# A change to a kernel

A Trainium2 kernel in raw Bass. Each change is traced through the code before it is run; then its result is given, and at the end why.

## The inputs

From the reference program:

~~~python
kernel_name = 'mk_vit_tower_d1_tok_img1024_r4_8afc2c'
~~~

The reference program's inputs, by name, type and shape:

~~~text
x: float32 [64, 3, 96, 96]
L0_tok_ln1_w: float32 [768]
L0_tok_ln1_b: float32 [768]
L0_tok_lin_w: float32 [768, 256]
L0_tok_lin_b: float32 [256]
L0_tok_ln2_w: float32 [256]
L0_tok_ln2_b: float32 [256]
L0_tok_pos_embedding: float32 [1, 37, 256]
L0_tok_cls_token: float32 [1, 1, 256]
L0_attn_Wq: float32 [256, 256]
L0_attn_bq: float32 [256]
L0_attn_Wk: float32 [256, 256]
L0_attn_bk: float32 [256]
L0_attn_Wv: float32 [256, 256]
L0_attn_bv: float32 [256]
L0_attn_Wo: float32 [256, 256]
L0_attn_bo: float32 [256]
L0_ffn_Wg: float32 [256, 1024]
L0_ffn_bg: float32 [1024]
L0_ffn_Wu: float32 [256, 1024]
L0_ffn_bu: float32 [1024]
L0_ffn_Wd: float32 [1024, 256]
L0_ffn_bd: float32 [256]
L0_ffn_Wq: float32 [256, 512]
L0_ffn_keys: float32 [4, 64, 2, 64]
L0_ffn_down_embed: float32 [1024, 256]
L0_ffn_up_embed: float32 [1024, 256]
~~~

## The kernel

This version passes the check below. Parts that the changes do not touch are left out, as marked.

~~~python
from contextlib import ExitStack
import concourse.bass as bass
from concourse import mybir
F32 = mybir.dt.float32
F32R = mybir.dt.float32r
BF16 = mybir.dt.bfloat16
ALU = mybir.AluOpType
ACT = mybir.ActivationFunctionType
AX = mybir.AxisListType.X
B, CH, IMG, P = 64, 3, 96, 16
NP_ = (IMG // P) ** 2
S = NP_ + 1
PD = P * P * CH
D = 256
H, DK = 16, 16
G = 3
R = G * S
C = R + 1
NA = -(-B // G)
KP = PD // 128
KG = 2
KD = D // 128
HC = H // KD
HB = H // 4
QR = 32
# ... lines 26 to 32 left out
PW = 2 * 128
PH, NK, RET = 4, 64, 64
# ... lines 35 to 39 left out
def late(t, n):
    return not isinstance(t, int) or t >= n
def steps(engine, body, n, ahead, behind):
    first = -ahead
# ... lines 44 to 53 left out
def tile_at(j, u, k):
    q = u + k
    return 2 * j + q, j + q // 2, q % 2
def vit_tower(nc, I, out, h1_dram):
    with ExitStack() as ctx:
        def sb(name, shape, dt=F32):
            return ctx.enter_context(nc.sbuf_tensor(name, shape, dt))
        def sem(name):
# ... lines 62 to 69 stand in the diff
        eps = sb("eps", [128, 1])
        mhalf = sb("mhalf", [128, 1])
# ... lines 72 to 76 left out
        simw_hi = sb("simw_hi", [128, KD, 2 * PH * NK], F32R)
        simw_lo = sb("simw_lo", [128, KD, 2 * PH * NK], F32R)
        h1 = sb("h1", [C, 2, D])
        w_lin = sem("w_lin")
        w_a = sem("w_a")
        w_sim = sem("w_sim")
        w_b = sem("w_b")
        w_b2 = sem("w_b2")
        w_b3 = sem("w_b3")
        const_f = sem("const_f")
# ... lines 87 to 105 stand in the diff
        wide_lo = sem("wide_lo")
        simw_ps = sem("simw_ps")
# ... lines 108 to 120 left out
        grid = sb("grid", [128, PH, T8, T8])
        best = sb("best", [128, PH, T8])
        rel = sb("rel", [128, PH, T8])
        neg_m = sb("neg_m", [128, PH])
        neg_lse = sb("neg_lse", [128, PH])
        with ExitStack() as cp:
            def sp_(name, shape, dt=F32):
# ... lines 128 to 139 stand in the diff
        wu_lo = sb("wu_lo", [128, KD, F], F32R)
        wg_hi = sb("wg_hi", [128, KD, F], F32R)
# ... lines 142 to 144 left out
        ps_x = ps("ps_x", [128, 512])
        ps_yl = ps("ps_yl", [128, 2, 512])
        ps_y = ps_yl[:, 0, :]
        ps_l = ps_yl[:, 1, :]
        ps_o = ps("ps_o", [128, 512])
        ps_s = ps("ps_s", [128, 4, 512])
        ps_m, ps_e, ps_out = ps_x, ps_yl, ps_o
# ... lines 152 to 163 left out
        def by_feature(pe, ps, w_hi, w_lo, c):
            p, half = c // 2, c % 2
            w = width(p)
            for i in range(HM):
                m = half * HM + i
                cols = slice(m * 128, (m + 1) * 128)
                dst = ps[:, i // 2, (i % 2) * PW:(i % 2) * PW + w]
# ... lines 171 to 201 left out
        def similarities(pe, t):
            p, cols = t // 2, slice(t % 2 * 128, t % 2 * 128 + 128)
# ... lines 204 to 215 left out
        def round_hfT(act, p):
# ... lines 217 to 221 left out
            act.activation(hfT_hi[:, p % 2, :, 0:w], by_k(ps_m, w), ACT.Copy).then_inc(q["hi_ready"], 1)
        def split_hfT(dve, p):
            w = width(p)
            dve.wait_ge(q["hi_ready"], p + 1)
            dve.tensor_tensor(hfT_lo[:, p % 2, :, 0:w], by_k(ps_m, w), hfT_hi[:, p % 2, :, 0:w],
                              ALU.subtract).then_inc(q["lo_ready"], 1)
        def copy_sims(act, t):
            act.wait_ge(q["sim_ps"], t + 1)
            if t >= 2:
                act.wait_ge(q["pair_ready"], PH * (t - 1))
            act.activation(sims[:, t % 2, :, :, :].rearrange("p a b c -> p (a b c)"), ps_m[:, :],
                           ACT.Copy).then_inc(q["sims_ready"], 1)
# ... lines 234 to 243 left out
        def scale_shift_f(pool, t):
# ... lines 245 to 250 left out
            pool.tensor_tensor(neg_mean[:, :], mvf[:, v, 0:1], minus_one[:, :], ALU.mult).then_inc(q["negmean_ready"], 1)
            pool.tensor_tensor(vef[:, :], mvf[:, v, 1:2], eps[:, :], ALU.add).then_inc(q["vef_ready"], 1)
# ... lines 253 to 256 left out
            pool.tensor_tensor(shift[:, v:v + 1], neg_mean[:, :], rstdf[:, v:v + 1],
                               ALU.mult).then_inc(q["shift_ready"], 1)
# ... lines 259 to 270 left out
        def top_pairs(dve, t):
            dve.wait_ge(q["top_ready"], t + 1)
            dve.tensor_tensor(grid[:, :, :, :],
                              top[:, 0, :, :].unsqueeze(3).to_broadcast([128, PH, T8, T8]),
                              top[:, 1, :, :].unsqueeze(2).to_broadcast([128, PH, T8, T8]),
                              ALU.add).then_inc(q["grid_ready"], 1)
# ... lines 277 to 281 left out
        def relative(dve, t):
            dve.wait_ge(q["best_ready"], t + 1)
            dve.tensor_scalar(neg_m[:, :], best[:, :, 0], -1.0, None, ALU.mult).then_inc(q["negm_ready"], 1)
            dve.tensor_tensor(rel[:, :, :], best[:, :, :],
                              best[:, :, 0:1].to_broadcast([128, PH, T8]),
                              ALU.subtract).then_inc(q["rel_ready"], 1)
        with ExitStack() as ca:
            def sa(name, shape, dt=F32):
                return ca.enter_context(nc.sbuf_tensor(name, shape, dt))
# ... lines 291 to 296 stand in the diff
            wq = sa("wq", [128, KD, D])
            wk = sa("wk", [128, KD, D])
            wv = sa("wv", [128, KD, D])
            wo = sa("wo", [128, KD, D])
            bv = sa("bv", [C, D])
            bo = sa("bo", [C, D])
            mask_b = sa("mask_b", [128, 2 * C + 2 * HB * C], BF16)
            simw = sa("simw", [128, KD, 2 * PH * NK])
# ... lines 305 to 315 left out
            mv1 = sa("mv1", [C, 2, 2])
# ... lines 317 to 319 left out
            rstd = sa("rstd", [C, 3, 2])
# ... lines 321 to 344 left out
            mv2_ready = sem("mv2_ready")
            st3_ready = sem("st3_ready")
# ... lines 347 to 352 stand in the diff
            xT_ready = sem("xT_ready")
            lin_ps = sem("lin_ps")
            y_ready = sem("y_ready")
# ... lines 356 to 368 left out
            mask_zero = sem("mask_zero")
# ... lines 370 to 377 left out
            rden_ready = sem("rden_ready")
            oT_ready = sem("oT_ready")
# ... lines 380 to 409 stand in the diff
            def _(sp):
                def load_x(t, j, u):
                    if late(t, 2):
                        sp.wait_ge(st1_ready, t - 1)
                    sp.dma_start(xin[:, u, :], I["x"][t, :, :]).then_inc(x_loaded[u], 16)
                def load_xT(t, j, u):
                    if late(t, 2):
                        sp.wait_ge(xT_ready, t - 1)
                    sp.dma_start(xT[:, u, :, :], I["xT"][t, :, :, :]).then_inc(xT_loaded[u], 16)
                def store(t, j, u):
                    sp.wait_ge(h1_ready, t + 1)
                    if isinstance(t, int) and t == NA - 1:
                        new = B - (NA - 1) * G
                        sp.dma_start(h1_dram[(B - new) * S:B * S, :],
                                     h1[R - new * S:R, u, :]).then_inc(h1_stored[u], 16)
                    else:
                        sp.dma_start(h1_dram[bass.ds(t * R, R), :], h1[0:R, u, :]).then_inc(h1_stored[u], 16)
                def body(j, u, has):
# ... lines 428 to 432 left out
                    if has(3) and not has(4):
                        for v in (0, 1):
                            sp.wait_ge(h1_stored[v], 16 * (3 - v))
                        for v in range(4):
                            sp.dma_start(hx[:, v, :], h1_dram[v * 128:(v + 1) * 128, :]).then_inc(h_loaded[v], 16)
# ... lines 438 to 455 stand in the diff
                for r in range(H // HB):
                    sp.dma_start(diag[C:C + 4, r * HB:(r + 1) * HB, :],
                                 mask_b[0:4, 2 * C + HB * C:2 * C + 2 * HB * C]
                                 .rearrange("p (a b) -> p a b", a=HB)).then_inc(mask_moved, 16)
                sp.wait_ge(const_c, 1)
                sp.dma_start(sum_lhs[C:C + 4, :], mask_b[0:4, C:2 * C]).then_inc(mask_moved, 16)
                load_x(3, 1, 1)
                load_xT(3, 1, 1)
                for dst, src in loads_b:
                    sp.dma_start(dst, src).then_inc(w_b2, 16)
                steps(sp, body, NA, 4, 1)
# ... lines 467 to 476 stand in the diff
                pool.memset(minus_one[:, :], -1.0).then_inc(const_f, 1)
                pool.wait_ge(const_f, 3)
                def make_rstd(k, t, var, dst, done):
                    if late(t, 1):
                        pool.wait_ge(done, t)
                    pool.tensor_tensor(ve[:, k, :], var, eps[0:C, :], ALU.add).then_inc(ve_ready[k], 1)
                    pool.wait_ge(ve_ready[k], t + 1)
                    pool.tensor_tensor(dst, ve[:, k, :], mhalf[0:C, :], ALU.pow).then_inc(done, 1)
                def rstd_x(t, j, u):
                    pool.wait_ge(mv1_ready, t + 1)
# ... lines 487 to 492 stand in the diff
                        pool.wait_ge(h_ready, t - 1)
                    make_rstd(1, t, mv2[:, u, 1:2], rstd[:, 1, u:u + 1], rstd2_ready)
                def scale_shift_h(t, j, u):
                    pool.wait_ge(mv3_ready, t + 1)
                    if late(t, 1):
                        pool.wait_ge(hn_ready, t)
                        pool.wait_ge(shift3_ready, t)
                    pool.tensor_tensor(neg_mu3[:, :], mv3[:, u, 0:1], minus_one[0:C, :],
                                       ALU.mult).then_inc(negmu3_ready, 1)
# ... lines 502 to 504 left out
                    pool.tensor_tensor(shift3[:, u:u + 1], neg_mu3[:, :], rstd[:, 2, u:u + 1],
                                       ALU.mult).then_inc(shift3_ready, 1)
                def residual_base(t, j, u):
                    if not late(t, 1):
                        pool.wait_ge(w_a, n_loads_a)
# ... lines 510 to 512 left out
                    pool.tensor_tensor(hb[:, u, :], h[:, u, :], bo[:, :], ALU.add).then_inc(hb_ready, 1)
                def diagonals(t, b):
                    heads = slice(b * HB, (b + 1) * HB)
                    pool.wait_ge(max_ready, 4 * t + b + 1)
                    pool.tensor_tensor(diag[0:C, heads, :],
                                       nident[:, :].unsqueeze(1).to_broadcast([C, HB, C]),
                                       mx[:, heads].unsqueeze(2).to_broadcast([C, HB, C]),
                                       ALU.mult).then_inc(diag_ready, 1)
# ... lines 521 to 540 left out
            def _(dve):
# ... lines 542 to 545 left out
                    dve.memset(ones_eo[:, e, e * DK:(e + 1) * DK], 1.0).then_inc(heads_ready, 1)
                def fold_gain():
# ... lines 548 to 564 stand in the diff
                    dve.tensor_tensor(bq_even_odd[:, :, :], bq[:, :].unsqueeze(2).to_broadcast([128, KD, 2]),
                                      parity[:, :].unsqueeze(1).to_broadcast([128, KD, 2]),
# ... lines 567 to 575 stand in the diff
                    dve.tensor_tensor(pos_add[:, :], pos_add[:, :], pos[:, :], ALU.add).then_inc(pos_ready, 1)
# ... lines 577 to 581 left out
                def normaliser(t, j, u):
                    dve.wait_ge(pv_ps, t + 1)
                    dve.reciprocal(rden[:, :, :],
                                   ps_o[:, KD * C:2 * KD * C].rearrange("p (k c) -> p k c", k=KD)).then_inc(rden_ready, 1)
                def normalise(t, j, u):
                    dve.wait_ge(rden_ready, t + 1)
                    dve.tensor_tensor(oT[:, :, :], ps_o[:, 0:KD * C].rearrange("p (k c) -> p k c", k=KD),
                                      rden[:, :, :], ALU.mult).then_inc(oT_ready, 1)
# ... lines 590 to 597 left out
                def residual(t, j, u):
                    dve.wait_ge(wo_ps, t + 1)
                    dve.wait_ge(hb_ready, t + 1)
                    if late(t, 2):
# ... lines 602 to 604 left out
                    dve.tensor_tensor(h1[:, u, :], ps_o[0:C, 0:D], hb[:, u, :], ALU.add).then_inc(h1_ready, 1)
                def stats1(t, j, u):
                    dve.wait_ge(x_loaded[u], 16 * (j + 1))
# ... lines 608 to 619 stand in the diff
                    dve.wait_ge(xT_hi_ready, t + 1)
                    if late(t, 1):
                        dve.wait_ge(lin_ps, t)
                    if not isinstance(t, int):
                        dve.wait_ge(st3_ready, t)
                    dve.tensor_tensor(xT_lo[:, :, :], xT[:, u, :, :], xT_hi[:, :, :],
                                      ALU.subtract).then_inc(xT_ready, 1)
                def weigh(t, j, u):
# ... lines 628 to 630 left out
                    dve.scalar_tensor_tensor(yw[:, :], y[:, :], mv2[:, u, 0:1], ln2_w[:, :],
                                             ALU.subtract, ALU.mult).then_inc(yw_ready, 1)
                def tokens(t, j, u):
# ... lines 634 to 638 left out
                    dve.scalar_tensor_tensor(h[:, u, :], yw[:, :], rstd[:, 1, u:u + 1], pos_add[:, :],
                                             ALU.mult, ALU.add).then_inc(h_ready, 1)
                    dve.wait_ge(h_ready, t + 1)
                    dve.bn_stats(st3[:, u, :], h[:, u, :]).then_inc(st3_ready, 1)
                def values(t, j, u):
                    dve.wait_ge(v_ps, t + 1)
                    dve.tensor_tensor(v_eo[:, u, :, :].rearrange("p h (e d) -> p h e d", e=2)[:, :, :, 0:DK],
                                      ps_l[0:C, 0:D].rearrange("p (h e d) -> p h e d", e=2, d=DK),
                                      bv[:, :].rearrange("p (h e d) -> p h e d", e=2, d=DK),
                                      ALU.add).then_inc(v_ready, 1)
                def low_simw():
                    dve.wait_ge(simw_hi_ready, 1)
                    dve.tensor_tensor(simw_lo[:, :, :], simw[:, :, :], simw_hi[:, :, :],
                                      ALU.subtract).then_inc(simw_ready, 1)
                def low_wide(n, lo, w, hi):
                    dve.wait_ge(wide_hi, n + 1)
                    dve.tensor_tensor(lo[:, :, :], w[:, :, :], hi[:, :, :], ALU.subtract).then_inc(wide_lo, 1)
                def body(j, u, has):
# ... lines 657 to 669 stand in the diff
                        split_hfT(dve, 0)
                    if has(-1):
                        normaliser(*tile_at(j, u, -1))
                        normalise(*tile_at(j, u, -1))
# ... lines 674 to 681 stand in the diff
                        values(*tile_at(j, u, 1))
# ... lines 683 to 704 left out
            def _(act):
                def norm3(t, j, u):
                    act.wait_ge(shift3_ready, t + 1)
                    act.activation(hn[:, :], h[:, u, :], ACT.Identity, bias=shift3[:, u:u + 1],
                                   scale=rstd[:, 2, u:u + 1]).then_inc(hn_ready, 1)
                def round_xT(t, j, u):
                    act.wait_ge(xT_loaded[u], 16 * (j + 1))
                    if late(t, 1):
                        act.wait_ge(lin_ps, t)
# ... lines 714 to 722 stand in the diff
                def round_simw():
                    act.wait_ge(simw_ps, 1)
                    act.activation(simw[:, :, :], ps_s[:, 0:KD, :], ACT.Copy)
                    act.activation(simw_hi[:, :, :], ps_s[:, 0:KD, :], ACT.Copy).then_inc(simw_hi_ready, 1)
                def copy_hnT(t, j, u):
                    act.wait_ge(hnT_ps, t + 1)
                    act.activation(hnT[:, :, :], ps_y[:, 0:KD * C].rearrange("p (k c) -> p k c", k=KD),
                                   ACT.Copy).then_inc(hnT_ready, 1)
                def copy_k(t, j, u):
                    if not late(t, 1):
                        act.wait_ge(w_a, n_loads_a)
# ... lines 734 to 746 left out
                def copy_q(t, j, u):
                    act.wait_ge(q_ps, t + 1)
                    for c in range(KD):
                        for e in range(2):
                            i = act.activation(q_eo[:, c, e, :], ps_y[:, c * C:(c + 1) * C], ACT.Identity,
                                               bias=bq_even_odd[:, c, e:e + 1], scale=parity[:, e:e + 1])
                    i.then_inc(q_ready, 1)
                def body(j, u, has):
                    if has(1):
                        norm3(*tile_at(j, u, 1))
                    if has(3):
# ... lines 758 to 763 stand in the diff
                        copy_k(*tile_at(j, u, 1))
# ... lines 765 to 776 left out
                    if has(1) and not has(2):
# ... lines 778 to 814 stand in the diff
                    if late(t, 1):
                        pe.wait_ge(p_ready, t)
                    for c in range(KD):
                        for e in range(2):
                            for r in range(NQ):
                                s = 2 * c + e
                                pe.matmul(ps_s[0:C, r, s * C:(s + 1) * C], q_eo[r * QR:(r + 1) * QR, c, e, :],
# ... lines 822 to 831 left out
                def scores(t, j, u):
                    for c in range(KD):
                        for r in range(NQ):
                            if c == 0:
                                pe.wait_ge(max_ready, 4 * t + r + 1)
                            pe.matmul(ps_s[0:C, r, 2 * c * C:2 * (c + 1) * C], kT[r * QR:(r + 1) * QR, c, :],
                                      q_eo[r * QR:(r + 1) * QR, c, :, :], start=c == 0, stop=False)
                def transpose_hn(t, j, u):
                    pe.wait_ge(hn_ready, t + 1)
                    if late(t, 1):
                        pe.wait_ge(q_ready, t)
                    for k in range(KD):
# ... lines 844 to 849 stand in the diff
                                  start=False, stop=True).then_inc(st_ps, 1)
                def project_v(t, j, u, late_y):
                    pe.wait_ge(hnT_ready, t + 1)
                    if not late(t, 1):
                        pe.wait_ge(w_a, n_loads_a)
                    pe.wait_ge(y_ready, late_y)
# ... lines 856 to 864 left out
                def project_q(t, j, u):
                    for m in range(KD):
                        for k in range(KD):
                            i = pe.matmul(ps_y[:, m * C:(m + 1) * C], wq[:, k, m * 128:(m + 1) * 128], hnT[:, k, :],
                                          start=k == 0, stop=k == KD - 1)
# ... lines 870 to 879 stand in the diff
                    if late(t, 2):
                        pe.wait_ge(v_ready, t - 1)
                    elif late(t, 1):
                        pe.wait_ge(y_ready, t)
# ... lines 884 to 889 stand in the diff
                    i.then_inc(lin_ps, 1)
                def weighted_values(t, j, u):
                    pe.wait_ge(p_ready, t + 1)
                    pe.wait_ge(v_ready, t + 1)
                    if late(t, 1):
# ... lines 895 to 902 left out
                    for c in range(KD):
                        for e in range(2):
                            for r in range(NQ):
                                n = r * HB + 2 * c + e
                                i = pe.matmul(ps_o[r * QR:(r + 1) * QR, (KD + c) * C:(KD + c + 1) * C],
# ... lines 908 to 910 left out
                def body(j, u, has):
# ... lines 912 to 919 stand in the diff
                    if last:
# ... lines 921 to 951 left out
        with ExitStack() as cb:
# ... lines 953 to 978 left out
            def _(sp):
                def load_h(t):
                    sp.wait_ge(q["hf_ready"], t - 3)
                    sp.dma_start(hx[:, t % 4, :], h1_dram[rows_at(t):rows_at(t) + 128, :]).then_inc(h_loaded[t % 4], 16)
                def load_residual(t):
                    if t >= 2:
                        sp.wait_ge(stored[t % 2], 16 * (t // 2))
                    sp.dma_start(hr[:, t % 2, :],
                                 h1_dram[rows_at(t):rows_at(t) + 128, :]).then_inc(hr_loaded[t % 2], 16)
                def store(t):
                    sp.wait_ge(q["res_ready"], t + 1)
# ... lines 990 to 992 left out
                sp.dma_start(bd[:, :], I["bd"].to_broadcast([128, D])).then_inc(w_b3, 16)
                sp.dma_start(up[:, :, :], I["up"]).then_inc(w_b3, 16)
                for u in (0, 1):
                    sp.wait_ge(h1_stored[u], 16 * ((NA + 1 - u) // 2))
# ... lines 997 to 1003 left out
                for u in (0, 1):
                    sp.wait_ge(stored[u], 16 * ((NB + 1 - u) // 2))
            @block.gpsimd
            def _(pool):
                pool.memset(heads_one[:, :], float(PH)).then_inc(q["const_ready"], 1)
                pool.wait_ge(w_b3, 32)
                def add_heads(t, half, done):
                    n = 2 * half + 1
                    if half == 0:
                        pool.wait_ge(q["picked_ready"], PH * t + n + 1)
# ... lines 1014 to 1029 left out
            def _(dve):
# ... lines 1031 to 1037 left out
                def split_hid(c):
                    p, half = c // 2, c % 2
# ... lines 1040 to 1060 left out
                def pick(t, n):
                    dve.wait_ge(q["epair_ready"], PH * t + n + 1)
                    dst = pair[:, n, :, :].rearrange("p a b -> p (a b)")
                    if n % 2 == 0:
                        if t:
                            dve.wait_ge(q["coefT_ps"], t)
                        dst = coef[:, n // 2, :]
# ... lines 1068 to 1086 left out
                def weights(t):
                    p, cols = t // 2, slice(t % 2 * 128, t % 2 * 128 + 128)
# ... lines 1089 to 1139 left out
            def _(act):
# ... lines 1141 to 1150 left out
                def expert_silu(c):
                    p, half = c // 2, c % 2
# ... lines 1153 to 1171 left out
                def round_hid(c):
                    p, half = c // 2, c % 2
# ... lines 1174 to 1182 left out
                def shares(t, n):
                    act.wait_ge(q["lse_ready"], t + 1)
                    act.wait_ge(q["pair_ready"], PH * t + n + 1)
# ... lines 1186 to 1218 left out
            def _(pe):
                def mlp_out(t):
                    p, cols = t // 2, slice(t % 2 * 128, t % 2 * 128 + 128)
# ... lines 1222 to 1229 left out
                def transpose_coef(t):
                    if t + 2 < 2 * NP:
                        pe.wait_ge(q["gate_ready"], t + 3)
                    for half in range(2):
                        if t == NB - 1:
                            pe.wait_ge(q["last_ready"], half + 1)
                        else:
                            pe.wait_ge(q["high_done" if half else "low_done"], 16 * (t + 1))
# ... lines 1238 to 1268 left out
def kernel(**inputs):
    import numpy as np
    import concourse.bacc as bacc
    from concourse.bass_utils import run_bass_kernel_spmd
    a = {k.replace("L0_", ""): np.asarray(v) for k, v in inputs.items()}
    def rows(w):
# ... lines 1275 to 1280 stand in the diff
    for t in range(NA):
        for g in range(G):
            x[t, g * S + 1:(g + 1) * S] = patches[min(G * t, B - G) + g]
    xT = x.reshape(NA, C, KP, 128).transpose(0, 3, 2, 1)
    image = np.zeros((G, C), np.float32)
    for g in range(G):
# ... lines 1287 to 1291 left out
    mask = np.concatenate([
        np.concatenate([ones, image_q]), np.concatenate([ones, image]),
        np.tile(np.concatenate([far, near_k]), (1, HB)), np.tile(np.concatenate([far, near_q]), (1, HB)),
    ], axis=1)
    feeds = {
        "x": x, "xT": xT,
        "ident": np.eye(128, dtype=np.float32),
# ... lines 1299 to 1316 stand in the diff
    nc = bacc.Bacc("TRN2", target_bir_lowering=False, num_devices=1)
    args = {k[3:]: nc.dram_tensor(k, v.shape, F32, kind="ExternalInput").ap() for k, v in feeds.items()}
# ... lines 1319 to 1323 left out
~~~

## The check

Each version is built for the chip and then run in the instruction-level simulator with its race detector on. The run must end, and the outputs must be finite and agree with the reference within bounds. A version can fail by a data race, a semaphore race, a deadlock, NaN or inf, wrong values, a read of memory that it has not written, or a refusal by the build. The simulator fills memory that was never written with NaN and refuses most reads of bytes that still belong to an earlier tile. The race detector takes semaphore waits and drains, with what follows from them, as order. Queue order serves between TensorE's matmuls and transposes, except in the row-tile case below; on another engine it does not order a compute instruction's write after an earlier compute instruction's read, whatever the distance. It also counts as data races, when nothing orders them, two engines on one PSUM bank and 32-partition quadrant, reads included; two matmuls from different row tiles of one tiling mode into one bank and quadrant; and two Pool instructions in which different Q7 cores both read or both write the same 16 partitions, the cores being counted from each operand's start partition. A wait on an engine's compute instruction covers its earlier compute instructions. Most reads of SBUF or PSUM bytes last written under another tensor's name are refused, padding included.

## Change 1, to the kernel above

~~~diff
--- before.py
+++ after.py
@@ -62,8 +62,6 @@
             return ctx.enter_context(nc.semaphore(name))
         ident = sb("ident", [128, 128])
         parity = sb("parity", [128, 2])
-        ln1_w = sb("ln1_w", [128, KP])
-        ln1_b = sb("ln1_b", [128, KP])
         bq = sb("bq", [128, KD])
         bq_even_odd = sb("bq_even_odd", [128, KD, 2])
         bk = sb("bk", [128, KD])
@@ -87,19 +85,18 @@
         const_c = sem("const_c")
         mask_ready = sem("mask_ready")
         mask_moved = sem("mask_moved")
-        rep_ready = sem("rep_ready")
+        rows_ps = sem("rows_ps")
+        rows_ready = sem("rows_ready")
+        spread_ps = sem("spread_ps")
+        w_bias = sem("w_bias")
         bias_ready = sem("bias_ready")
         heads_ready = sem("heads_ready")
         fold_ready = sem("fold_ready")
-        share_ready = sem("share_ready")
-        col_mean_ps = sem("col_mean_ps")
-        centred = sem("centred")
+        ones_ready = sem("ones_ready")
         lin_hi_ready = sem("lin_hi_ready")
         lin_lo_ready = sem("lin_lo_ready")
         simw_hi_ready = sem("simw_hi_ready")
-        bias_ps = sem("bias_ps")
         pos_ready = sem("pos_ready")
-        pos_zero = sem("pos_zero")
         h1_stored = [sem("h1_stored0"), sem("h1_stored1")]
         h_loaded = [sem("h_loaded0"), sem("h_loaded1"), sem("h_loaded2"), sem("h_loaded3")]
         wide_hi = sem("wide_hi")
@@ -128,12 +125,12 @@
                 return cp.enter_context(nc.sbuf_tensor(name, shape, dt))
             lin_w = sp_("lin_w", [128, KP, D])
             lin_f = sp_("lin_f", [128, KP, D])
-            lin_c = sp_("lin_c", [128, KP, D])
             mask_f = sp_("mask_f", [128, 2 * C + 2 * HB * C])
-            wqf = sp_("wqf", [RET, 2 * PH, D])
-            keys = sp_("keys", [RET, 2 * PH, NK])
-            ln1_b_rep = sp_("ln1_b_rep", [128, KP, C])
-            share = sp_("share", [128, 128])
+            wqf = sp_("wqf", [2 * RET, PH, D])
+            keys = sp_("keys", [2 * RET, PH, NK])
+            ln1_wb = sp_("ln1_wb", [128, KP, QR + 1])
+            rows_sb = sp_("rows_sb", [QR + 1, D])
+            ones_f = sp_("ones_f", [QR + 1, C])
         down_hi = sb("down_hi", [128, KD, NE], F32R)
         down_lo = sb("down_lo", [128, KD, NE], F32R)
         wu_hi = sb("wu_hi", [128, KD, F], F32R)
@@ -291,6 +288,9 @@
             lin_hi = sa("lin_hi", [128, KP, D], F32R)
             lin_lo = sa("lin_lo", [128, KP, D], F32R)
             lin_bias = sa("lin_bias", [C, D])
+            colsum = sa("colsum", [C, D])
+            off = sa("off", [C, D])
+            mr = sa("mr", [C, 2])
             ln2_w = sa("ln2_w", [C, D])
             pos = sa("pos", [C, D])
             pos_add = sa("pos_add", [C, D])
@@ -347,6 +347,9 @@
             mv3_ready = sem("mv3_ready")
             ve_ready = [ctx.enter_context(nc.semaphore(f"ve_ready{k}")) for k in range(3)]
             rstd1_ready = sem("rstd1_ready")
+            mr_ready = sem("mr_ready")
+            off_ready = sem("off_ready")
+            colsum_ready = sem("colsum_ready")
             rstd2_ready = sem("rstd2_ready")
             rstd3_ready = sem("rstd3_ready")
             xT_hi_ready = sem("xT_hi_ready")
@@ -380,30 +383,22 @@
             wo_ps = sem("wo_ps")
             h1_ready = sem("h1_ready")
             block = ca.enter_context(nc.Block())
-            loads_lin = [
-                (ident[:, :], I["ident"]), (ln1_w[:, :], I["ln1_w"]), (ln1_b[:, :], I["ln1_b"]),
+            loads_a = [
+                (parity[:, :], I["parity"]), (bk[:, :], I["bk"]), (bq[:, :], I["bq"]), (ident[:, :], I["ident"]),
             ]
-            loads_a = [(lin_bias[:, :], I["lin_b"].to_broadcast([C, D])), (parity[:, :], I["parity"])]
             loads_a2 = [
                 (wv[:, :, :], I["wv"]), (wk[:, :, :], I["wk"]), (wq[:, :, :], I["wq"]),
-                (bk[:, :], I["bk"]), (bq[:, :], I["bq"]), (bv[:, :], I["bv"].to_broadcast([C, D])),
+                (bv[:, :], I["bv"].to_broadcast([C, D])),
                 (nident[:, :], I["nident"]), (bo[:, :], I["bo"].to_broadcast([C, D])), (wo[:, :, :], I["wo"]),
             ]
             loads_mask = [(mask_f[r * QR:r * QR + 4, :], I["mask"]) for r in range(NQ)]
-            loads_rows = []
-            for g in range(G):
-                loads_rows += [
-                    (ln2_w[g * S + 1:(g + 1) * S, :], I["ln2_w"].to_broadcast([NP_, D])),
-                    (pos_add[g * S + 1:(g + 1) * S, :], I["ln2_b"].to_broadcast([NP_, D])),
-                    (pos_add[g * S:g * S + 1, :], I["cls"]),
-                    (pos[g * S:(g + 1) * S, :], I["pos"]),
-                ]
+            loads_rows = [(ln2_w[:, :], I["ln2_w"]), (pos_add[:, :], I["ln2_b_cls"]), (pos[:, :], I["pos"])]
             loads_b = [
                 (down[:, :, :], I["down"]),
                 (wg[:, :, :], I["wg"]), (wu[:, :, :], I["wu"]), (bg[:, :], I["bg"]), (bu[:, :], I["bu"]),
                 (wd[:, :, :], I["wd"]),
             ]
-            n_loads_lin = 16 * (len(loads_lin) + 1)
+            n_loads_lin = 16 * 2
             n_loads_a = 16 * (len(loads_a) + len(loads_a2) + len(loads_mask))
             n_loads_rows = 16 * len(loads_rows)
             @block.sync
@@ -438,18 +433,14 @@
                 load_xT(0, 0, 0)
                 sp.dma_start(lin_w[:, :, :], I["lin_w"]).then_inc(w_lin, 16)
                 load_x(0, 0, 0)
-                load_xT(1, 0, 1)
-                load_x(1, 0, 1)
                 for dst, src in ((wqf[:, :, :], I["wqf"]), (keys[:, :, :], I["keys"])):
                     sp.dma_start(dst, src).then_inc(w_sim, 16)
+                load_xT(1, 0, 1)
+                for dst, src in loads_rows:
+                    sp.dma_start(dst, src).then_inc(w_b, 16)
+                load_x(1, 0, 1)
                 for dst, src in loads_a2:
                     sp.dma_start(dst, src).then_inc(w_a, 16)
-                sp.wait_ge(mask_zero, 1)
-                for dst, src in loads_mask:
-                    sp.dma_start(dst, src).then_inc(w_a, 16)
-                sp.wait_ge(pos_zero, 3)
-                for dst, src in loads_rows:
-                    sp.dma_start(dst, src).then_inc(w_b, 16)
                 load_x(2, 1, 0)
                 load_xT(2, 1, 0)
                 sp.wait_ge(mask_ready, 1)
@@ -467,10 +458,7 @@
             @block.gpsimd
             def _(pool):
                 pool.memset(mask_f[:, :], 0.0).then_inc(mask_zero, 1)
-                pool.memset(share[:, :], 1.0 / PD).then_inc(share_ready, 1)
-                pool.memset(ln2_w[:, :], 0.0).then_inc(pos_zero, 1)
-                pool.memset(pos_add[:, :], 0.0).then_inc(pos_zero, 1)
-                pool.memset(pos[:, :], 0.0).then_inc(pos_zero, 1)
+                pool.memset(ones_f[:, :], 1.0).then_inc(ones_ready, 1)
                 pool.memset(sum_lhs[:, :], 1.0).then_inc(const_c, 1)
                 pool.memset(eps[:, :], EPS).then_inc(const_f, 1)
                 pool.memset(mhalf[:, :], -0.5).then_inc(const_f, 1)
@@ -487,6 +475,9 @@
                     if late(t, 2):
                         pool.wait_ge(y_ready, t - 1)
                     make_rstd(0, t, mv1[:, u, 1:2], rstd[:, 0, u:u + 1], rstd1_ready)
+                    pool.wait_ge(rstd1_ready, t + 1)
+                    pool.tensor_tensor(mr[:, u:u + 1], mv1[:, u, 0:1], rstd[:, 0, u:u + 1],
+                                       ALU.mult).then_inc(mr_ready, 1)
                 def rstd_y(t, j, u):
                     pool.wait_ge(mv2_ready, t + 1)
                     if late(t, 2):
@@ -548,17 +539,12 @@
                     dve.wait_ge(w_lin, n_loads_lin)
                     for k in range(0, KP, KG):
                         dve.tensor_tensor(lin_f[:, k:k + KG, :], lin_w[:, k:k + KG, :],
-                                          ln1_w[:, k:k + KG].unsqueeze(2).to_broadcast([128, KG, D]),
+                                          ln1_wb[:, k:k + KG, 0:1].to_broadcast([128, KG, D]),
                                           ALU.mult).then_inc(fold_ready, 1)
-                def centre():
-                    dve.wait_ge(col_mean_ps, 1)
-                    for k in range(0, KP, KG):
-                        dve.tensor_tensor(lin_c[:, k:k + KG, :], lin_f[:, k:k + KG, :],
-                                          ps_m[:, 0:D].unsqueeze(1).to_broadcast([128, KG, D]),
-                                          ALU.subtract).then_inc(centred, 1)
+                def low_linear():
                     for k in range(0, KP, KG):
                         dve.wait_ge(lin_hi_ready, k // KG + 1)
-                        dve.tensor_tensor(lin_lo[:, k:k + KG, :], lin_c[:, k:k + KG, :], lin_hi[:, k:k + KG, :],
+                        dve.tensor_tensor(lin_lo[:, k:k + KG, :], lin_f[:, k:k + KG, :], lin_hi[:, k:k + KG, :],
                                           ALU.subtract).then_inc(lin_lo_ready, 1)
                 def bf16_masks():
                     dve.wait_ge(w_a, n_loads_a)
@@ -567,9 +553,11 @@
                                       ALU.mult).then_inc(bqe_ready, 1)
                     dve.tensor_copy(mask_b[:, :], mask_f[:, :]).then_inc(mask_ready, 1)
                 def fold_bias():
-                    bf16_masks()
-                    dve.wait_ge(bias_ps, 1)
-                    dve.tensor_tensor(lin_bias[:, :], ps_o[0:C, 0:D], lin_bias[:, :], ALU.add).then_inc(bias_ready, 1)
+                    dve.wait_ge(spread_ps, 1)
+                    dve.tensor_copy(colsum[:, :], ps_m[0:C, 0:D]).then_inc(colsum_ready, 1)
+                    dve.wait_ge(w_bias, 16)
+                    dve.tensor_tensor(lin_bias[:, :], ps_m[0:C, D:2 * D], lin_bias[:, :], ALU.add).then_inc(bias_ready, 1)
+                    dve.wait_ge(colsum_ready, 1)
                     dve.wait_ge(bias_ready, 1)
                 def positions():
                     dve.wait_ge(w_b, n_loads_rows)
@@ -608,12 +596,16 @@
                     dve.bn_stats(st1[:, u, 0:6], xin[:, u, 0:PD // 2])
                     dve.bn_stats(st1[:, u, 6:12], xin[:, u, PD // 2:PD]).then_inc(st1_ready, 1)
                 def embed(t, j, u):
-                    if not late(t, 1):
-                        fold_bias()
+                    dve.wait_ge(mr_ready, t + 1)
+                    if late(t, 1):
+                        dve.wait_ge(y_ready, t)
+                    dve.scalar_tensor_tensor(off[:, :], colsum[:, :], mr[:, u:u + 1], lin_bias[:, :],
+                                             ALU.mult, ALU.subtract).then_inc(off_ready, 1)
                     dve.wait_ge(lin_ps, t + 1)
                     dve.wait_ge(rstd1_ready, t + 1)
-                    dve.scalar_tensor_tensor(y[:, :], ps_l[0:C, 0:D], rstd[:, 0, u:u + 1], lin_bias[:, :],
-                                             ALU.mult, ALU.add).then_inc(y_ready, 1)
+                    dve.wait_ge(off_ready, t + 1)
+                    dve.scalar_tensor_tensor(y[:, :], ps_l[0:C, 0:D], rstd[:, 0, u:u + 1], off[:, :],
+                                             ALU.mult, ALU.subtract).then_inc(y_ready, 1)
                     dve.wait_ge(y_ready, t + 1)
                     dve.bn_stats(st2[:, u, :], y[:, :]).then_inc(st2_ready, 1)
                 def split_xT(t, j, u):
@@ -657,13 +649,13 @@
                     t2, u2 = tile_at(j, u, 2)[::2]
                     t3, u3 = tile_at(j, u, 3)[::2]
                     if has(2):
-                        if not late(t2, 1):
-                            centre()
                         embed(*tile_at(j, u, 2))
                     if has(0):
                         row_max(*tile_at(j, u, 0), 0, 1)
                     if has(2):
                         aggregate(st2_ready, mv2, st2, mv2_ready, t2, u2)
+                    if has(2) and not has(1):
+                        split_xT(*tile_at(j, u, 3))
                     if has(0):
                         row_max(*tile_at(j, u, 0), 1, 4)
                     if has(0) and not has(1):
@@ -674,8 +666,13 @@
                     if has(2):
                         weigh(*tile_at(j, u, 2))
                         tokens(*tile_at(j, u, 2))
-                    if has(3):
+                    if has(2) and not has(1):
+                        bf16_masks()
+                    if has(3) and (has(1) or not has(2)):
                         split_xT(*tile_at(j, u, 3))
+                    if has(3) and not has(2):
+                        low_linear()
+                        fold_bias()
                     if has(2):
                         aggregate(st3_ready, mv3, st3, mv3_ready, t2, u2)
                     if has(1):
@@ -714,9 +711,12 @@
                     act.activation(xT_hi[:, :, :], xT[:, u, :, :], ACT.Copy).then_inc(xT_hi_ready, 1)
                 def round_weights():
                     for k in range(0, KP, KG):
-                        act.wait_ge(centred, k // KG + 1)
-                        act.activation(lin_hi[:, k:k + KG, :], lin_c[:, k:k + KG, :],
+                        act.wait_ge(fold_ready, k // KG + 1)
+                        act.activation(lin_hi[:, k:k + KG, :], lin_f[:, k:k + KG, :],
                                        ACT.Copy).then_inc(lin_hi_ready, 1)
+                def copy_rows():
+                    act.wait_ge(rows_ps, 1)
+                    act.activation(rows_sb[:, :], ps_o[0:QR + 1, 0:D], ACT.Copy).then_inc(rows_ready, 1)
                 def round_wide(hi, w):
                     act.wait_ge(w_b2, 16 * len(loads_b))
                     act.activation(hi[:, :, :], w[:, :, :], ACT.Copy).then_inc(wide_hi, 1)
@@ -758,6 +758,8 @@
                         round_xT(*tile_at(j, u, 3))
                         if not late(tile_at(j, u, 3)[0], 1):
                             round_weights()
+                            copy_rows()
+                        if has(2) and not has(1):
                             round_simw()
                     if has(1):
                         copy_hnT(*tile_at(j, u, 1))
@@ -778,37 +780,32 @@
                         round_wide(wg_hi, wg)
                         norm_f(act, 0)
                         norm_f(act, 1)
-                for dst, src in loads_lin:
-                    act.dma_start(dst, src).then_inc(w_lin, 16)
+                act.dma_start(ln1_wb[:, :, :], I["ln1_wb"]).then_inc(w_lin, 16)
+                act.dma_start(lin_bias[:, :], I["lin_b"].to_broadcast([C, D])).then_inc(w_bias, 16)
                 for dst, src in loads_a:
                     act.dma_start(dst, src).then_inc(w_a, 16)
-                act.wait_ge(w_lin, n_loads_lin)
-                act.activation(ln1_b_rep[:, :, :], ln1_b[:, :].unsqueeze(2).to_broadcast([128, KP, C]),
-                               ACT.Copy).then_inc(rep_ready, 1)
+                act.wait_ge(mask_zero, 1)
+                for dst, src in loads_mask:
+                    act.dma_start(dst, src).then_inc(w_a, 16)
                 steps(act, body, NA, 3, 1)
                 copy_sims(act, 0)
             @block.tensor
             def _(pe):
-                def bias_product():
-                    pe.wait_ge(rep_ready, 1)
+                def row_products():
+                    pe.wait_ge(w_lin, n_loads_lin)
                     for k in range(KP):
-                        i = pe.matmul(ps_o[0:C, 0:D], ln1_b_rep[:, k, :], lin_w[:, k, :],
+                        i = pe.matmul(ps_o[0:QR + 1, 0:D], ln1_wb[:, k, :], lin_w[:, k, :],
                                       start=k == 0, stop=k == KP - 1)
-                    i.then_inc(bias_ps, 1)
-                def column_means():
-                    pe.wait_ge(share_ready, 1)
-                    for k in range(KP):
-                        if k % KG == 0:
-                            pe.wait_ge(fold_ready, k // KG + 1)
-                        i = pe.matmul(ps_m[:, 0:D], share[:, :], lin_f[:, k, :], start=k == 0, stop=k == KP - 1)
-                    i.then_inc(col_mean_ps, 1)
-                def prepare(t, j, u):
-                    column_means()
-                    bias_product()
-                    fold_similarities()
+                    i.then_inc(rows_ps, 1)
+                def spread_rows():
+                    pe.wait_ge(rows_ready, 1)
+                    pe.wait_ge(ones_ready, 1)
+                    pe.matmul(ps_m[0:C, 0:D], ones_f[0:1, :], rows_sb[0:1, :], start=True, stop=True)
+                    pe.matmul(ps_m[0:C, D:2 * D], ones_f[QR:QR + 1, :], rows_sb[QR:QR + 1, :],
+                              start=True, stop=True).then_inc(spread_ps, 1)
                 def scores_for_max(t, j, u):
                     if not late(t, 1):
-                        pe.wait_ge(mask_moved, 16 * (H // HB + 1))
+                        pe.wait_ge(mask_ready, 1)
                         pe.wait_ge(simw_hi_ready, 1)
                     pe.wait_ge(k_ready, t + 1)
                     pe.wait_ge(q_ready, t + 1)
@@ -844,6 +841,8 @@
                         i = pe.transpose(ps_y[:, k * C:(k + 1) * C], hn[:, k * 128:(k + 1) * 128], ident[0:C, 0:C])
                     i.then_inc(hnT_ps, 1)
                 def shift(t, j, u):
+                    if not late(t, 1):
+                        pe.wait_ge(mask_moved, 16 * (H // HB + 1))
                     for b in range(4):
                         pe.wait_ge(diag_ready, 4 * t + b + 1)
                         pe.matmul(ps_s[0:C, b, 0:HB * C], sum_lhs[:, :], diag[:, b * HB:(b + 1) * HB, :],
@@ -870,10 +869,13 @@
                     i.then_inc(q_ps, 1)
                 def fold_similarities():
                     pe.wait_ge(w_sim, 32)
-                    for k in range(KD):
-                        for n in range(2 * PH):
-                            i = pe.matmul(ps_s[:, k, n * NK:(n + 1) * NK], wqf[:, n, k * 128:(k + 1) * 128],
-                                          keys[:, n, :], start=True, stop=True)
+                    for n in range(PH):
+                        for k in range(KD):
+                            for e in range(2):
+                                m, cols = 2 * n + e, slice((k ^ e) * 128, (k ^ e) * 128 + 128)
+                                rows = slice(e * RET, (e + 1) * RET)
+                                i = pe.matmul(ps_s[:, k ^ e, m * NK:(m + 1) * NK], wqf[rows, n, cols],
+                                              keys[rows, n, :], start=True, stop=True)
                     i.then_inc(simw_ps, 1)
                 def linear(t, j, u):
                     pe.wait_ge(xT_ready, t + 1)
@@ -884,6 +886,8 @@
                     for k in range(KP):
                         if not late(t, 1) and k % KG == 0:
                             pe.wait_ge(lin_lo_ready, k // KG + 1)
+                        if not late(t, 1) and k == KG:
+                            spread_rows()
                         pe.matmul(ps_l[0:C, 0:D], xT_hi[:, k, :], lin_lo[:, k, :], start=k == 0, stop=False)
                         pe.matmul(ps_l[0:C, 0:D], xT_hi[:, k, :], lin_hi[:, k, :], start=False, stop=False)
                         i = pe.matmul(ps_l[0:C, 0:D], xT_lo[:, k, :], lin_hi[:, k, :], start=False, stop=k == KP - 1)
@@ -912,8 +916,10 @@
                     t2 = tile_at(j, u, 2)[0]
                     if has(2):
                         if not late(t2, 1):
-                            prepare(*tile_at(j, u, 2))
+                            row_products()
                         linear(*tile_at(j, u, 2))
+                        if not late(t2, 1):
+                            fold_similarities()
                     last = has(0) and not has(1)
                     if has(0):
                         scores_for_max(*tile_at(j, u, 0))
@@ -1275,6 +1281,18 @@
         return np.ascontiguousarray(w.reshape(-1, 128, w.shape[1]).transpose(1, 0, 2))
     def cols(b):
         return np.ascontiguousarray(b.reshape(-1, 128).T)
+    def image_rows(w):
+        r = np.zeros((C, D), np.float32)
+        for g in range(G):
+            r[g * S:(g + 1) * S] = w
+        return r
+    def token_rows(first, other):
+        return image_rows(np.concatenate([first[None], np.tile(other, (NP_, 1))]))
+    def halves(w):
+        return np.ascontiguousarray(w.reshape(RET, PH, 2, -1).transpose(2, 0, 1, 3).reshape(2 * RET, PH, -1))
+    ln1_wb = np.zeros((128, KP, QR + 1), np.float32)
+    ln1_wb[:, :, 0] = cols(a["tok_ln1_w"])
+    ln1_wb[:, :, QR] = cols(a["tok_ln1_b"])
     n = IMG // P
     patches = a["x"].reshape(B, CH, n, P, n, P).transpose(0, 2, 4, 3, 5, 1).reshape(B, NP_, PD)
     x = np.zeros((NA, C, PD), np.float32)
@@ -1299,18 +1317,19 @@
         "nident": -np.eye(C, dtype=np.float32),
         "parity": np.tile(np.kron(np.eye(2, dtype=np.float32), np.ones((DK, 1), np.float32)), (NQ, 1)),
         "mask": mask,
-        "ln1_w": cols(a["tok_ln1_w"]), "ln1_b": cols(a["tok_ln1_b"]),
+        "ln1_wb": ln1_wb,
         "lin_w": rows(a["tok_lin_w"]), "lin_b": a["tok_lin_b"][None],
-        "ln2_w": a["tok_ln2_w"][None], "ln2_b": a["tok_ln2_b"][None],
-        "cls": a["tok_cls_token"][0], "pos": a["tok_pos_embedding"][0],
+        "ln2_w": token_rows(np.zeros(D, np.float32), a["tok_ln2_w"]),
+        "ln2_b_cls": token_rows(a["tok_cls_token"][0, 0], a["tok_ln2_b"]),
+        "pos": image_rows(a["tok_pos_embedding"][0]),
         "wq": rows(a["attn_Wq"].T), "wk": rows(a["attn_Wk"].T), "wv": rows(a["attn_Wv"].T),
         "wo": rows(a["attn_Wo"].T),
         "bq": cols(a["attn_bq"]), "bk": cols(a["attn_bk"]),
         "bv": a["attn_bv"][None], "bo": a["attn_bo"][None],
         "wg": rows(a["ffn_Wg"]), "wu": rows(a["ffn_Wu"]), "wd": rows(a["ffn_Wd"]),
         "bg": cols(a["ffn_bg"]), "bu": cols(a["ffn_bu"]), "bd": a["ffn_bd"][None],
-        "wqf": np.ascontiguousarray(a["ffn_Wq"].reshape(D, 2 * PH, RET).transpose(2, 1, 0)),
-        "keys": np.ascontiguousarray(a["ffn_keys"].transpose(3, 2, 0, 1).reshape(RET, 2 * PH, NK)),
+        "wqf": halves(a["ffn_Wq"].reshape(D, 2 * PH, RET).transpose(2, 1, 0)),
+        "keys": halves(a["ffn_keys"].transpose(3, 2, 0, 1).reshape(RET, 2 * PH, NK)),
         "down": rows(a["ffn_down_embed"].T), "up": rows(a["ffn_up_embed"]),
     }
     feeds = {f"in_{k}": np.ascontiguousarray(v) for k, v in feeds.items()}
~~~

### Trace

1. Hunks in order:
- ln1_w and ln1_b leave. Semaphores rows_ps, rows_ready, spread_ps, w_bias and ones_ready come in; rep, share, col-mean, centred, bias_ps and pos_zero go.
- Scoped tensors: lin_c, share and ln1_b_rep go. wqf and keys become 128 partitions; ln1_wb, rows_sb and ones_f are new.
- colsum, off and mr are new, with mr_ready, off_ready and colsum_ready.
- Load lists are regrouped: ident moves to w_a, and the rows come prebuilt.
- SP start-up is reordered; mask loads move to the Activation queue.
- Pool: memset of ones_f, and the product mr.
- DVE: fold_gain from ln1_wb, low_linear, fold_bias, embed through off, new body order.
- ACT: round_weights from lin_f, copy_rows, later round_simw.
- PE: row_products into ps_o, spread_rows into ps_m, fold_similarities over two 64-row halves, later mask_moved wait.
- Host: ln1_wb, halves and padded rows.

2. Constants: S = 37, R = 111, C = 112, KP = 6, KD = 2, QR = 32, PH = 4, RET = 64. n_loads_lin is 32: one w_lin increment from lin_w on SP and one from ln1_wb on ACT. n_loads_rows is 48, matching three w_b DMAs. w_bias gets one DMA, 16. w_sim gets two, 32. The w_a total counts loads_a, loads_a2 and loads_mask, all still issued once. The counts close.

3. Arithmetic. rows_sb row 0 is ln1_w times lin_w, the column sums of lin_f; row 32 is ln1_b times lin_w. off = colsum*mean*rstd - lin_bias, and y = lin*rstd - off, so y = rstd*(x·lin_f) - mean*rstd*colsum + bias. That is the layer norm followed by the linear map. halves sends index m = 2n+e to partitions e*64 on, slot n, as `m, cols = 2 * n + e` uses it. The values close.

4. First-trip liveness. PE row_products needs only w_lin. ACT round_xT, round_weights and copy_rows need xT_loaded, fold_ready 1..3 and rows_ps. DVE split_xT(0), then low_linear, needs xT_hi_ready and lin_hi_ready. PE linear(0) does k = 0 and 1 after lin_lo_ready 1, and at k = 2 (KG) spread_rows waits on rows_ready and ones_ready. DVE fold_bias waits on spread_ps, which needs lin_lo_ready 2 (already issued by DVE before fold_bias). No cycle here.

5. Is ident read before it has landed, now that it counts on w_a? transpose_hn(0) waits on hn_ready. In the trip with has(2) and not has(1), DVE runs bf16_masks, which holds `dve.wait_ge(w_a, n_loads_a)`, before the st3 aggregate. From there mv3_ready, shift3_ready and hn_ready follow. The chain covers ident, and likewise parity and bq.

6. Can SP hang at `sp.wait_ge(mask_ready, 1)`? Before it, SP has issued xT for tiles 0 to 2 and x for 0 to 2, as well as loads_rows and loads_a2. DVE reaches bf16_masks after embed(0), split_xT(1) and tokens(0), none of which needs tile 3. The masks need mask_zero from Pool's first instruction and DMAs on ACT's queue. No cycle in the printed lines.

7. off and mr reuse. off for tile t is written after `dve.wait_ge(y_ready, t)`, which covers the read by y of tile t-1. mr slot u at tile t is written after y_ready >= t-1, which covers off of tile t-2 on the same in-order completion. The aggregate call for mv1 is in left-out lines, so its order against Pool's mr read rests there.

8. PSUM users: ps_o rows 0..32 are written by row_products and read by copy_rows behind rows_ps. ps_m is written by spread_rows and read by fold_bias behind spread_ps. Cross-engine accesses there are ordered. The accumulation left open in ps_l across spread_rows sits in a different bank, so its start flags do not touch it.

9. spread_rows on PE: `pe.matmul(ps_m[0:C, 0:D], ones_f[0:1, :], rows_sb[0:1, :], start=True, stop=True)` followed directly by `pe.matmul(ps_m[0:C, D:2 * D], ones_f[QR:QR + 1, :], rows_sb[QR:QR + 1, :],`. The first has one contraction row at partition 0, the second one row at partition 32. TensorE Part 3 of the Trainium skill puts the row tile where lhsT and rhs start, here 0 and 32, and says such tiles overlap in time. Both have M = 112, so the tiling mode is the same. Both outputs lie in ps_m, one 2 KiB bank ([128, 512] fp32), on partitions 0 to 111, so the same bank and quadrants 0 to 3. Does the column split 0:256 against 256:512 save it? The Trainium skill's PSUM page measures two TensorE writes from different row tiles of one mode into one bank and quadrant as a collision. The check also counts the bank and quadrant, not bytes.

10. Does anything order the pair? No wait stands between the two lines, and the only increment is on the second. Queue order does not serve across row tiles of one tiling mode in one bank and quadrant. The older scores code gives each row tile r its own bank in `ps_s[0:C, r, ...]`; spread_rows does not. The pair is unordered on every schedule.

11. fold_similarities, n = 0: k=0,e=0 is rows 0:64 into bank 0; k=0,e=1 is rows 64:128 into bank 1; k=1,e=0 is rows 0:64 into bank 1; k=1,e=1 is rows 64:128 into bank 0. Neighbours within one k differ in bank, but the second and third share bank 1 from row tiles 64 and 0 with no wait between. The third shares its row tile with the first, not with the second. So the `k ^ e` swap only shifts the meeting; this is a second instance of the same fault, met after linear(0).

12. Remaining: operands of the new Pool and DVE instructions are in SBUF, except ps_m and ps_l, which DVE may read one at a time. ones_f, rows_sb (33 rows) and ln1_wb are fully written before use. image_rows zeroes row 111, so the padded row is defined.

13. Forecast: nothing found stops the run before linear(0). The first fault is the unordered row-tile pair into ps_m, with the pairs in fold_similarities after it. A data race on a PSUM bank is expected; the doubt is whether the detector sees these small matmuls as separate row tiles.

Verdict before the run: it fails with a data race (chance of passing: 17 in 100).

### Result

The version failed with a data race.

~~~text
PsumBankConflict: PSUM bank conflict (core 0): PE WRITE(ps_x) and the earlier PE WRITE(ps_x) both use PSUM bank 0, partitions 0-31, and nothing orders them: the earlier instruction is PE instruction #13 and engine PE is only synchronized with PE instructions through #6. PSUM collision: two Tensor Engine matmuls from different row tiles (stationary operands at SBUF partitions 0 and 32, tiling mode 32x128) write the same PSUM bank quadrant (partitions 0-111 and 0-111) without ordering. The PE array runs different row tiles of one tiling mode concurrently; on trn2 this is NRT error 1004 (PSUM_COLLISION) at 4 or more fp32 columns per matmul and silently wrong sums at 1-2 columns.
Prior Instruction I-1532 :  PE Matmult wait:S[ones_ready]>=1 out=[dt.float32@ps_x_set:[[512, 112], [1, 256]]] in=[dt.float32@rows_sb_set:[[256, 1], [1, 256]], dt.float32@ones_f_set:[[112, 1], [1, 112]]] start_tensor_calc=True stop_tensor_calc=True tile_size=(32, 128) tile_position=(0, 0) 
Current Instruction I-1533 :  PE Matmult out=[dt.float32@ps_x_set+256:[[512, 112], [1, 256]]] in=[dt.float32@rows_sb_set+8192:[[256, 1], [1, 256]], dt.float32@ones_f_set+3584:[[112, 1], [1, 112]]] start_tensor_calc=True stop_tensor_calc=True tile_size=(32, 128) tile_position=(32, 0)  update:S[spread_ps]++1
~~~

## Trying a fix

Steps 9 and 10 found this fault: I-1532 and I-1533 are the two spread_rows matmuls, row tiles 0 and 32, meeting in ps_x bank 0. Each needs completion ordered before the next. Step 11's fold_similarities pairs need the same between their k passes.

~~~diff
--- before.py
+++ after.py
@@ -554,5 +554,5 @@
                     dve.tensor_copy(mask_b[:, :], mask_f[:, :]).then_inc(mask_ready, 1)
                 def fold_bias():
-                    dve.wait_ge(spread_ps, 1)
+                    dve.wait_ge(spread_ps, 2)
                     dve.tensor_copy(colsum[:, :], ps_m[0:C, 0:D]).then_inc(colsum_ready, 1)
                     dve.wait_ge(w_bias, 16)
@@ -722,5 +722,5 @@
                     act.activation(hi[:, :, :], w[:, :, :], ACT.Copy).then_inc(wide_hi, 1)
                 def round_simw():
-                    act.wait_ge(simw_ps, 1)
+                    act.wait_ge(simw_ps, 2)
                     act.activation(simw[:, :, :], ps_s[:, 0:KD, :], ACT.Copy)
                     act.activation(simw_hi[:, :, :], ps_s[:, 0:KD, :], ACT.Copy).then_inc(simw_hi_ready, 1)
@@ -801,5 +801,7 @@
                     pe.wait_ge(rows_ready, 1)
                     pe.wait_ge(ones_ready, 1)
-                    pe.matmul(ps_m[0:C, 0:D], ones_f[0:1, :], rows_sb[0:1, :], start=True, stop=True)
+                    pe.matmul(ps_m[0:C, 0:D], ones_f[0:1, :], rows_sb[0:1, :],
+                              start=True, stop=True).then_inc(spread_ps, 1)
+                    pe.wait_ge(spread_ps, 1)
                     pe.matmul(ps_m[0:C, D:2 * D], ones_f[QR:QR + 1, :], rows_sb[QR:QR + 1, :],
                               start=True, stop=True).then_inc(spread_ps, 1)
@@ -870,6 +872,8 @@
                 def fold_similarities():
                     pe.wait_ge(w_sim, 32)
-                    for n in range(PH):
-                        for k in range(KD):
+                    for k in range(KD):
+                        if k:
+                            pe.wait_ge(simw_ps, k)
+                        for n in range(PH):
                             for e in range(2):
                                 m, cols = 2 * n + e, slice((k ^ e) * 128, (k ^ e) * 128 + 128)
@@ -877,5 +881,5 @@
                                 i = pe.matmul(ps_s[:, k ^ e, m * NK:(m + 1) * NK], wqf[rows, n, cols],
                                               keys[rows, n, :], start=True, stop=True)
-                    i.then_inc(simw_ps, 1)
+                        i.then_inc(simw_ps, 1)
                 def linear(t, j, u):
                     pe.wait_ge(xT_ready, t + 1)
~~~

The wait on spread_ps orders the two row tiles. In fold_similarities each k pass keeps one bank per row tile, and the wait on simw_ps separates the swapped passes. Both semaphores now reach 2, and the printed consumers wait for 2. The waits name earlier TensorE instructions, so they add no cycle. The remaining risk is a later fault that the first one hid, or a waiter in left-out lines. Chance of passing: 76 in 100.

The patched version passed the check.

The pass confirms the diagnosis of `spread_rows`. The patch cures both pairs with completion waits, though neither hunk was tested alone, and the patched version was not run on a chip. It gives up the overlap of the two spread products and of the two k passes; the halves may still overlap within a pass. A bank per row tile, as in `ps_s[0:C, r, ...]` of the score code, would need no such waits.

## Why change 1 failed

The rule is in the message and on the Trainium skill's PSUM page: two row tiles of one tiling mode may not write one bank and quadrant unordered, and disjoint columns do not help. Before the change, `share` and `ln1_b_rep` spanned all 128 partitions, and `wqf` and `keys` started at partition 0 only, so no pair of row tiles arose here.

A chip would be harmed: the skill page measured error 1004 at 4 or more columns per matmul, and the spread products write 256 each.

The trace in hindsight. The forecast was right. Steps 9 and 10 decided it, and they hold. The result settles step 13's doubt whether such small matmuls count as separate row tiles: the message prints their tile size and positions. Step 11's second fault recounts correctly, but the failing run stopped before it. The patched version orders those pairs too, so its pass does not show that they would have been reported. Step 7's order of mr against the mv1 aggregate rests on left-out lines; the patched version passed with it unchanged.

To carry over. When a change feeds matmuls of one tiling mode from operands at different start partitions, compare the row tile, PSUM bank and quadrants of each pair with no wait between them; disjoint columns in one bank and quadrant do not separate row tiles.
